# A change to a kernel

A Trainium2 kernel in raw Bass. Each change is traced through the code before it is run; then its result is given, and at the end why.

## The inputs

From the reference program:

~~~python
kernel_name = 'mk_flamingo_gated_d1_seqx_r2_d109e3'
~~~

The reference program's inputs, by name, type and shape:

~~~text
x: float32 [8, 512, 2048]
ctx_4096: float32 [8, 512, 2048]
mask_Bx1x4096_ff1: float32 [8, 1, 2048]
g_xattn: float32 [1]
g_ffn: float32 [1]
L0_xattn_Wq: float32 [256, 512]
L0_xattn_bq: float32 [256]
L0_xattn_Wk: float32 [256, 512]
L0_xattn_bk: float32 [256]
L0_xattn_Wv: float32 [256, 512]
L0_xattn_bv: float32 [256]
L0_xattn_Wo: float32 [512, 256]
L0_xattn_bo: float32 [512]
L0_ffn_W_res: float32 [16, 2048]
L0_ffn_W_pre: float32 [4, 2048]
L0_ffn_W_post: float32 [4, 2048]
L0_ffn_H_res_base: float32 [4, 4]
L0_ffn_H_pre_base: float32 [4]
L0_ffn_H_post_base: float32 [4]
L0_ffn_gate: float32 [1]
L0_ffn_W_branch: float32 [512, 512]
~~~

## The kernel

This version passes the check below. Parts that the changes do not touch are left out, as marked.

~~~python
from contextlib import ExitStack
import concourse.bass as bass
from concourse import mybir
F32 = mybir.dt.float32
BF16 = mybir.dt.bfloat16
ALU = mybir.AluOpType
ACT = mybir.ActivationFunctionType
AX = mybir.AxisListType
P = 128
B, D, S = 8, 512, 2048
W = 128
HEADS, DH = 8, 32
E = HEADS * DH
DT = D // P
ET = E // P
HPT = P // DH
CH = 4 * W
NC = S // CH
WPC = CH // W
UPC = WPC * ET
UNITS = NC * UPC
NG = B * NC
NU = B * UNITS
SCALE = float(DH) ** -0.5
NEG = -float(2 ** 40)
LN_EPS = 1e-5
RMS_EPS = 1.1920929e-07
N = 4
C = S // N
NL = 32
ITERS = 50
TAU = 0.1
RETURN = 25
LG = 4
ROWS = 3 * DH
STACKED = 16 * (6 * HPT + 1)
SC = S // P
SMALL = 7
SCALED = [(it, half) for it in range(1, ITERS) for half in range(2) if half or it not in (1, RETURN + 1)]
HALVES = 2 * (ITERS - 1)
FIRST = -2 * UPC
RING = 4
NORM_AT, HI_X_AT, LOW_X_AT = [2, 3, 4, 5], [3, 4, 5, 6], [4, 5, 6, 7]
HI_CTX_AT, LOW_CTX_AT = [0, 0, 1, 4], [1, 2, 3, 5]
T_AT, LOGITS_AT, SELECT_AT = [1, 3, 4, 4], 5, 6
STAT_B_AT = [2, 4]
STAT_AT = UPC + STAT_B_AT[1]
SOFTMAX_AT = STAT_AT + 4
SINK_AT = SOFTMAX_AT + 5
SINK = [(it, it + 1) for it in range(1, RETURN, 2)] + [(RETURN, None), (None, None)]
SINK += [(it, it + 1) for it in range(RETURN + 1, ITERS, 2)]
RETURN_AT = SINK_AT + SINK.index((RETURN, None))
TILE_AT = [52 + UPC * t for t in range(DT)]
assert SINK_AT + len(SINK) < TILE_AT[0]
LAST = NU + TILE_AT[-1] + UPC + 1
XS = DT * 4
XSN = 4
def chunk_step(g):
    return g // UPC, g % UPC
def at_step(g, lead, table):
    return [((g - r) // UPC - lead, i) for i, r in enumerate(table)
            if (g - r) % UPC == 0 and 0 <= (g - r) // UPC - lead < NG]
def ffn_at(g, e, width=1):
    f = (g - e) // UNITS - 1
    return [f] if (g - e) % UNITS == 0 and 0 <= f < B else []
def tiles_at(g, k):
    return [(f, t) for t in range(DT) for f in ffn_at(g, TILE_AT[t] + k)]
def sink_at(g):
    for f in range(B):
        n = g - UNITS * (f + 1) - SINK_AT
        if 0 <= n < len(SINK):
            return f, SINK[n]
    return None, (None, None)
def stat_steps(b):
    if b == 1:
        return [1 + p for p in range(XS)]
    last = UNITS * (b - 1) + 16
    return [last - UPC * (3 - p // 4) - (p % 4 == 0) for p in range(XS)]
STAT_PIECES = {}
# ... lines 80 to 91 left out
    if 0 <= G - 1 < NG and r in (4, 5):
        made += [("o", G - 1, 2 * (r - 4)), ("o", G - 1, 2 * (r - 4) + 1)]
    if g == -1:
        made.append(("csum", 0, 0))
    return made
BANKED = [x for g in range(FIRST, LAST) for x in banked_at(g)]
PLACE = {x: n for n, x in enumerate(BANKED)}
def bcast(ap, axis, n):
    ap = ap.unsqueeze(axis)
    shape = list(ap.shape)
    shape[axis] = n
    return ap.broadcast_to(shape)
class Chain:
    def __init__(self, eng, sem):
        self.eng, self.sem, self.n = eng, sem, 0
    def link(self, ins):
        self.n += 1
        ins.then_inc(self.sem, 1)
        self.eng.wait_ge(self.sem, self.n)
def program(nc, x, ctx4, mask_bc, mask_t, gates, wq_t, bq, wk_t, bk, wv_t, bv, wo_t, bo, wf_t, base,
            w_branch, ident, stack_i, eye4, out):
    with ExitStack() as ctx:
        def sb(name, shape, dt=F32):
            return ctx.enter_context(nc.sbuf_tensor(name, shape, dt))
        def ps(name):
            return ctx.enter_context(nc.psum_tensor(name, [P, 512], F32))
        def sem(name):
            return ctx.enter_context(nc.semaphore(name))
        x1c = sb("x1c", [P, DT, CH])
        x1t = [sb("x1t_even", [P, S]), sb("x1t_odd", [P, S])]
        x1d = nc.dram_tensor("x1_dram", [B, D, S], F32)
        xs = sb("xs", [P, XSN, 512])
        xc = sb("xc", [P, DT, CH])
        ctx_raw = sb("ctx_raw", [P, DT, CH])
        ctx_hl = sb("ctx_hl", [P, 2, DT, CH], BF16)
        x_hl = sb("x_hl", [P, 2, 2, DT, CH], BF16)
        q_hl = sb("q_hl", [P, 2, ET, CH], BF16)
        k_hl = sb("k_hl", [P, 2, ET, CH], BF16)
        q_st = sb("q_st", [P, 2, ET, HPT, CH], BF16)
        k_st = sb("k_st", [P, 2, ET, HPT, CH], BF16)
        v_t = sb("v_t", [P, 2, WPC, E])
        probs = sb("probs", [P, 2, HPT * W])
        o_sb = sb("o_sb", [P, 2, ET, CH])
        g_sb = sb("g_sb", [P, 2, CH])
        maskbc = sb("maskbc", [P, NC, CH])
        neg_row = sb("neg_row", [1, CH], BF16)
        maskt = sb("maskt", [P, 2, S // W])
        key_bias = sb("key_bias", [P, 2, S // W])
        wq = sb("wq", [P, 2, DT, E], BF16)
        wk = sb("wk", [P, 2, DT, E], BF16)
        wv = sb("wv", [P, 2, DT, E], BF16)
        wo = sb("wo", [P, 2, ET, D], BF16)
        w_raw = [x1t[i // 2][:, i % 2 * (S // 2):(i % 2 + 1) * (S // 2)] for i in range(4)]
        wb = sb("wb", [P, C // P, C])
        wf = sb("wf", [P, SC, NL])
        bq_sb = sb("bq_sb", [P, ET])
        bk_sb = sb("bk_sb", [P, ET])
        bv_sb = sb("bv_sb", [P, ET])
        bo_sb = sb("bo_sb", [P, DT])
        base_sb = sb("base_sb", [P, NL])
        id_sb = sb("id_sb", [P, P])
        id_bf = sb("id_bf", [P, P], BF16)
        sti = sb("sti", [P, NL])
        eye_sb = sb("eye_sb", [P, N * N])
        eye_g = sb("eye_g", [P, N * N])
        gate_sb = sb("gate_sb", [P, 3])
        gt = sb("gt", [P, 8])
        ones = sb("ones", [P, P])
        spare = sb("spare", [P, 1])
        csum = sb("csum", [P, NL])
        bn_a = sb("bn_a", [P, DT, 4, 6])
        mv_a = sb("mv_a", [P, DT, 2])
        ra = sb("ra", [P, 5, DT])
        negm = sb("negm", [P, 2, HPT], BF16)
        lnden = sb("lnden", [P, 2, P])
        rden = sb("rden", [P, 2, P])
        bn_b = sb("bn_b", [P, DT, 4, 6])
        mv_b = sb("mv_b", [P, DT, 2])
        rb = sb("rb", [P, 2, 8, DT])
        logit = sb("logit", [P, DT, NL])
        soft = sb("soft", [P, DT, 2, N])
        smx = sb("smx", [P, DT * N])
        sln = sb("sln", [P, DT * N])
        sln_a = sb("sln_a", [P, DT * N])
        zl = sb("zl", [P, DT, N, N])
        ke = sb("ke", [P, DT, N, N])
        kp = sb("kp", [P, DT, N, N])
        sa = sb("sa", [P, DT, N])
        sv = sb("sv", [P, DT, N])
        ssum = sb("ssum", [P, DT * N])
        cmat = sb("cmat", [P, 2, DT, N, N])
        ccon = sb("ccon", [P, 2, DT, N])
        pre = sb("pre", [P, 2, DT, N])
        post = sb("post", [P, 2, DT, N])
        xt = sb("xt", [P, LG, 512])
        lgs = sb("lgs", [P, NC, 512])
        xpre = sb("xpre", [P, C])
        xpt = sb("xpt", [P, C])
        otile = sb("otile", [P, N, C])
        pool_ps = [ps(f"pr{i}") for i in range(RING)]
        s_ps = ps("s_ps")
        st_ps = ps("st_ps")
        av_ps = ps("av_ps")
        f1 = ps("f1")
        def bank(what):
            return pool_ps[PLACE[what] % RING]
        wq_loaded = sem("wq_loaded")
        wk_loaded = sem("wk_loaded")
        wv_loaded = sem("wv_loaded")
        wo_loaded = sem("wo_loaded")
        small_loaded = sem("small_loaded")
        ffn_loaded = sem("ffn_loaded")
        xs_loaded = [sem(f"xs_loaded{i}") for i in range(XSN)]
        xs_taken = sem("xs_taken")
        xc_loaded = sem("xc_loaded")
        ctx_loaded = sem("ctx_loaded")
        mask_loaded = [sem(f"mask_loaded{i}") for i in range(NC)]
        maskt_loaded = [sem(f"maskt_loaded{i}") for i in range(2)]
        stack_loaded = [sem(f"stack_loaded{i}") for i in range(2)]
        negrow_ready = sem("negrow_ready")
        w_hi = sem("w_hi")
        w_split = sem("w_split")
        wo_scaled = sem("wo_scaled")
        ctx_hi = sem("ctx_hi")
        ctx_split = sem("ctx_split")
        x_norm = sem("x_norm")
        x_hi = sem("x_hi")
        x_split = sem("x_split")
        qk_hi = sem("qk_hi")
        qk_ready = sem("qk_ready")
        v_ready = sem("v_ready")
        wo_read = sem("wo_read")
        t_copied = sem("t_copied")
        sel_read = sem("sel_read")
        xt_copied = sem("xt_copied")
        csum_read = sem("csum_read")
        bank_full = sem("bank_full")
        zeroed = sem("zeroed")
        consts_ready = sem("consts_ready")
        gates_act = sem("gates_act")
        mv_a_ready = sem("mv_a_ready")
        mv_b_ready = sem("mv_b_ready")
        rb_ready = sem("rb_ready")
        rs_req = sem("rs_req")
        rs_done = sem("rs_done")
        var_ready = sem("var_ready")
        pool_chain = sem("pool_chain")
        rs_act = sem("rs_act")
        xstat_ready = sem("xstat_ready")
        s_full = sem("s_full")
        max_done = sem("max_done")
        st_full = sem("st_full")
        exp_done = sem("exp_done")
        av_full = sem("av_full")
        ln_done = sem("ln_done")
        rden_done = sem("rden_done")
        o_done = sem("o_done")
        gelu_made = sem("gelu_made")
        gelu_hi = sem("gelu_hi")
        gelu_done = sem("gelu_done")
        x1_added = [sem(f"x1_added{i}") for i in range(2)]
        x1_stored = sem("x1_stored")
        x1t_loaded = [sem(f"x1t_loaded{i}") for i in range(2)]
        scale_made = sem("scale_made")
        kp_made = sem("kp_made")
        bias_ready = sem("bias_ready")
        lg_copied = sem("lg_copied")
        small_req = sem("small_req")
        small_done = sem("small_done")
        xp_first = sem("xp_first")
        xpre_ready = sem("xpre_ready")
        y_full = sem("y_full")
        y_read = sem("y_read")
        coef_ready = sem("coef_ready")
        acc_ready = sem("acc_ready")
        out_ready = sem("out_ready")
        out_stored = [sem(f"out_stored{i}") for i in range(2)]
        dve_setup = sem("dve_setup")
        dve_att = sem("dve_att")
        dve_ffn = sem("dve_ffn")
        xr = x.rearrange("b (t p) s -> b p t s", p=P)
        cr = ctx4.rearrange("b (t p) s -> b p t s", p=P)
        outr = out.rearrange("b (t p) s -> b t p s", p=P)
        x1dr = x1d.rearrange("b (t p) s -> b p t s", p=P)
        SMALL_LOADS = [(bq_sb[:], bq), (bk_sb[:], bk), (bv_sb[:], bv), (bo_sb[:], bo), (base_sb[:], base),
                       (id_sb[:], ident), (sti[:], stack_i), (eye_sb[:], eye4), (gate_sb[:], gates)]
        block = ctx.enter_context(nc.Block())
        def cols(G):
            return slice(G % NC * CH, (G % NC + 1) * CH)
        def o_part(G, et, m):
            both = o_sb[:, G % 2, et, :].bitcast(BF16)
            return both[:, m * CH:(m + 1) * CH]
        def place(k):
            G, r = divmod(k, UPC)
            return G, r // ET, r % ET
        @block.sync
        def _(sp):
            def load_xc(G):
                sp.dma_start(xc[:], xr[G // NC, :, :, cols(G)]).then_inc(xc_loaded, 16)
            def load_ctx(G):
                sp.dma_start(ctx_raw[:], cr[G // NC, :, :, cols(G)]).then_inc(ctx_loaded, 16)
            def load_mask(G):
                sp.dma_start(maskbc[:, G % NC, :], mask_bc[G // NC:G // NC + 1, cols(G)].broadcast_to([P, CH])
                             ).then_inc(mask_loaded[G % NC], 16)
            def load_maskt(b):
                sp.dma_start(maskt[:, b % 2, :], mask_t[b]).then_inc(maskt_loaded[b % 2], 16)
            def load_xs(b, p):
                q = XS * b + p
                if q >= XSN:
                    sp.wait_ge(xs_taken, q - XSN + 1)
                t, j = divmod(p, 4)
                sp.dma_start(xs[:, q % XSN, :], xr[b, :, t, j * 512:(j + 1) * 512]).then_inc(xs_loaded[q % XSN], 16)
            def store_x1(H):
                for i in range(2):
                    sp.wait_ge(x1_added[i], 16 * (H + 1))
                sp.dma_start(x1dr[H // NC, :, :, cols(H)], x1c[:]).then_inc(x1_stored, 16)
            def load_x1t(f, t):
                n = DT * f + t
                sp.wait_ge(x1_stored, 16 * NC * (f + 1))
                if n >= 2:
                    sp.wait_ge(out_ready, 2 * (n - 1))
                sp.dma_start(x1t[n % 2][:], x1dr[f, :, t, :]).then_inc(x1t_loaded[n % 2], 16)
            def stack(G, dst, blocks):
                for r, (src, part) in enumerate(blocks):
                    for h in range(HPT):
                        sp.dma_start(dst[r * DH:(r + 1) * DH, G % 2, :, h, :],
                                     src[h * DH:(h + 1) * DH, part, :, :]).then_inc(stack_loaded[G % 2], 16)
            def load_w(i, src, loaded):
                sp.dma_start(w_raw[i].rearrange("p (t e) -> p t e", t=src.shape[0] // P),
                             src.rearrange("(t p) e -> p t e", p=P)).then_inc(loaded, 16)
            for p in range(XSN):
                load_xs(0, p)
            load_w(0, wq_t, wq_loaded)
            load_w(1, wk_t, wk_loaded)
            for p in range(XSN, XS):
                load_xs(0, p)
            for dst, src in SMALL_LOADS:
                sp.dma_start(dst, src).then_inc(small_loaded, 16)
            load_xc(0)
            for G in range(NC - 1):
# ... lines 332 to 339 left out
            for g in range(FIRST, LAST):
# ... lines 341 to 365 left out
                        sp.wait_ge(wo_read, DT * G)
                    load_mask(G + 3)
                if u == UPC + 6 and g >= 0 and b + 2 < B:
                    sp.wait_ge(bias_ready, b + 1)
                    load_maskt(b + 2)
        @block.gpsimd
        def _(pool):
            def norm_x(G, t):
                if t == 0:
                    pool.wait_ge(xc_loaded, 16 * (G + 1))
                    pool.wait_ge(xstat_ready, G // NC + 1)
                nc.gpsimd.tensor_scalar(xc[:, t, :], xc[:, t, :], ra[:, 2, t:t + 1], ra[:, 4, t:t + 1],
                                        ALU.mult, ALU.add).then_inc(x_norm, 1)
            def split_x(G, t):
                pool.wait_ge(x_norm, DT * G + t + 1)
                pool.wait_ge(x_hi, DT * G + t + 1)
                nc.gpsimd.tensor_tensor(x_hl[:, G % 2, 1, t, :], xc[:, t, :], x_hl[:, G % 2, 0, t, :], ALU.subtract
                                        ).then_inc(x_split, 1)
            def split_ctx(G, t):
                pool.wait_ge(ctx_hi, DT * G + t + 1)
                ins = nc.gpsimd.tensor_tensor(ctx_hl[:, 1, t, :], ctx_raw[:, t, :], ctx_hl[:, 0, t, :], ALU.subtract)
                if t == DT - 1:
                    ins.then_inc(ctx_split, 1)
            def add_x(G, h):
                pool.wait_ge(wo_read, DT * G + 2 * h + 2)
                if G:
                    pool.wait_ge(x1_added[h], 16 * G)
                b = G // NC
                pool.dma_start(x1c[:, 2 * h:2 * h + 2, :], xr[b, :, 2 * h:2 * h + 2, cols(G)],
                               accum_op=ALU.add).then_inc(x1_added[h], 16)
            def store(f, t, pair):
                pool.wait_ge(out_ready, f * (2 * DT) + 2 * t + pair + 1)
                half = slice(2 * pair * C, 2 * (pair + 1) * C)
                pool.dma_start(outr[f, t, :, half], otile[:, 2 * pair:2 * pair + 2, :].rearrange("p n c -> p (n c)")
                               ).then_inc(out_stored[pair], 16)
            cp = Chain(pool, pool_chain)
            def newton(r, guess, value, work):
                cp.link(nc.gpsimd.tensor_tensor(work, guess, guess, ALU.mult))
                cp.link(nc.gpsimd.tensor_tensor(work, work, value, ALU.mult))
                cp.link(nc.gpsimd.tensor_scalar(work, work, -0.5, 1.5, ALU.mult, ALU.add))
                cp.link(nc.gpsimd.tensor_tensor(r, guess, work, ALU.mult))
            def variance(b):
                pool.wait_ge(mv_a_ready, b + 1)
                nc.gpsimd.tensor_scalar(ra[:, 0, :], mv_a[:, :, 1], LN_EPS, None, ALU.add).then_inc(var_ready, 1)
            def xstat(b):
                pool.wait_ge(var_ready, b + 1)
                pool.wait_ge(rs_act, 2 * b + 2)
                newton(ra[:, 2, :], ra[:, 3, :], ra[:, 0, :], ra[:, 1, :])
                cp.link(nc.gpsimd.tensor_tensor(ra[:, 4, :], mv_a[:, :, 0], ra[:, 2, :], ALU.mult))
                nc.gpsimd.tensor_scalar(ra[:, 4, :], ra[:, 4, :], -1.0, None, ALU.mult).then_inc(xstat_ready, 1)
            def stat_b(f, part):
                r = rb[:, f % 2]
                if part == 0:
                    pool.wait_ge(mv_b_ready, f + 1)
                    cp.link(nc.gpsimd.tensor_scalar(r[:, 7, :], mv_b[:, :, 0], -1.0, None, ALU.mult))
                    nc.gpsimd.tensor_scalar(r[:, 0, :], mv_b[:, :, 1], LN_EPS, None, ALU.add).then_inc(rs_req, 1)
                elif part == 1:
                    pool.wait_ge(rs_req, 2 * f + 1)
                    pool.wait_ge(rs_done, 4 * f + 2)
                    newton(r[:, 3, :], r[:, 2, :], r[:, 0, :], r[:, 1, :])
                    cp.link(nc.gpsimd.tensor_tensor(r[:, 6, :], r[:, 7, :], r[:, 3, :], ALU.mult))
                    cp.link(nc.gpsimd.tensor_tensor(r[:, 4, :], r[:, 3, :], r[:, 3, :], ALU.mult))
                    cp.link(nc.gpsimd.tensor_tensor(r[:, 4, :], r[:, 4, :], mv_b[:, :, 1], ALU.mult))
                    nc.gpsimd.tensor_scalar(r[:, 4, :], r[:, 4, :], RMS_EPS, None, ALU.add).then_inc(rs_req, 1)
                else:
                    pool.wait_ge(rs_req, 2 * f + 2)
                    pool.wait_ge(rs_done, 4 * f + 4)
                    newton(r[:, 5, :], r[:, 2, :], r[:, 4, :], r[:, 1, :])
                    nc.gpsimd.tensor_tensor(r[:, 5, :], r[:, 5, :], r[:, 3, :], ALU.mult).then_inc(rb_ready, 1)
            def scale(f, it, half):
                pool.wait_ge(scale_made, HALVES * f + 2 * (it - 1) + half)
                v = bcast(sa[:], 3, N) if half else bcast(sv[:], 2, N)
                nc.gpsimd.tensor_tensor(kp[:], ke[:], v, ALU.mult).then_inc(kp_made, 1)
            def scale_at(f, its, part):
                it, half = its[part // 2], part % 2
                if (it, half) in SCALED:
                    scale(f, it, half)
            pool.memset(q_st[ROWS:ROWS + 1], 1.0).then_inc(zeroed, 1)
            pool.wait_ge(zeroed, 1)
            variance(0)
            xstat(0)
            for g in range(FIRST, LAST):
                G, r = chunk_step(g)
                b, u = divmod(g, UNITS)
                f, its = sink_at(g)
                scale_at(f, its, 0)
                if g >= 0 and u == 17 and b + 1 < B:
                    variance(b + 1)
                if g >= 0 and u == 18 and b + 1 < B:
                    xstat(b + 1)
                for part in range(3):
                    for ready in ffn_at(g, STAT_AT + 1 + part):
                        stat_b(ready, part)
                for H, t in at_step(g, -2, NORM_AT):
                    norm_x(H, t)
                scale_at(f, its, 1)
                for H, t in at_step(g, -1, LOW_CTX_AT):
                    split_ctx(H, t)
                scale_at(f, its, 2)
                for H, t in at_step(g, -2, LOW_X_AT):
                    split_x(H, t)
                scale_at(f, its, 3)
                if 0 <= G - 1 < NG and r in (6, 7):
                    add_x(G - 1, r - 6)
                for done, t in tiles_at(g, 4):
                    store(done, t, 0)
                for done, t in tiles_at(g, 8):
                    store(done, t, 1)
            for pair in range(2):
                pool.wait_ge(out_stored[pair], 16 * DT * B)
        @block.tensor
        def _(pe):
            PARTS = ((0, 0), (0, 1), (1, 0))
            def bank_free(what):
                n = PLACE[what]
                if n < RING:
                    return
                kind, c, i = BANKED[n - RING]
                if kind == "q":
                    pe.wait_ge(qk_ready, 4 * c + i + 1)
                elif kind == "k":
                    pe.wait_ge(qk_ready, 4 * c + 2 + i + 1)
                elif kind == "v":
                    pe.wait_ge(v_ready, 2 * c + i + 1)
                elif kind == "o":
                    pe.wait_ge(wo_read, DT * c + i + 1)
                elif kind == "t":
                    pe.wait_ge(t_copied, LG * c + i + 1)
                elif kind == "lg":
                    pe.wait_ge(lg_copied, c + 1)
                elif kind == "sel":
                    pe.wait_ge(sel_read, c + 1)
                elif kind == "pre":
                    pe.wait_ge(xt_copied, DT * c + i + 1)
                else:
                    pe.wait_ge(csum_read, 1)
            def project_x(what):
                kind, G, i = what
                w = {"q": wq, "k": wk}[kind]
                if i == 0 and kind == "q":
                    pe.wait_ge(x_split, DT * (G + 1))
                if G == 0 and i == 0:
                    pe.wait_ge(w_split, 1 if kind == "q" else 2)
                for t in range(DT):
                    for a, m in PARTS:
                        ins = nc.tensor.matmul(bank(what)[:], w[:, a, t, i * P:(i + 1) * P], x_hl[:, G % 2, m, t, :],
                                               start=(t == 0 and a + m == 0), stop=(t == DT - 1 and a == 1))
                ins.then_inc(bank_full, 1)
            def project_ctx(what):
                kind, G, i = what
                if i == 0:
                    pe.wait_ge(ctx_split, G + 1)
                if G == 0 and i == 0:
                    pe.wait_ge(w_split, 3)
                for j in range(2):
                    win = slice((2 * i + j) * W, (2 * i + j + 1) * W)
                    for t in range(DT):
                        for a, m in PARTS:
                            ins = nc.tensor.matmul(bank(what)[:, j * E:(j + 1) * E], ctx_hl[:, a, t, win],
                                                   wv[:, m, t, :],
                                                   start=(t == 0 and a + m == 0), stop=(t == DT - 1 and a == 1))
                ins.then_inc(bank_full, 1)
            def output(what):
                kind, G, t = what
                if t == 0:
                    pe.wait_ge(gelu_done, ET * (G + 1))
                if t == 0 and G == 0:
                    pe.wait_ge(w_split, 4)
                for et in range(ET):
                    for a, m in PARTS:
                        ins = nc.tensor.matmul(bank(what)[:], wo[:, a, et, t * P:(t + 1) * P], o_part(G, et, m),
                                               start=(et == 0 and a + m == 0), stop=(et == ET - 1 and a == 1))
                ins.then_inc(bank_full, 1)
            def sum_w(what):
                pe.wait_ge(ffn_loaded, 32)
                pe.wait_ge(consts_ready, 1)
                for k in range(SC):
                    ins = nc.tensor.matmul(bank(what)[:, 0:NL], ones[:], wf[:, k, :], start=(k == 0),
                                           stop=(k == SC - 1))
                ins.then_inc(bank_full, 1)
            def transpose_x(what):
                kind, H, j = what
                if j == 0:
                    for h in range(2):
                        pe.wait_ge(x1_added[h], 16 * (H + 1))
                if H == 0 and j == 0:
                    pe.wait_ge(small_loaded, 16 * len(SMALL_LOADS))
                for t in range(DT):
                    ins = nc.tensor.transpose(bank(what)[:, t * P:(t + 1) * P], x1c[:, t, j * P:(j + 1) * P], id_sb[:])
                ins.then_inc(bank_full, 1)
            def logits(what):
                kind, H, i = what
                pe.wait_ge(t_copied, LG * (H + 1))
                for j in range(LG):
                    ins = nc.tensor.matmul(bank(what)[j * NL:(j + 1) * NL, :], wf[:, LG * (H % NC) + j, :], xt[:, j, :],
                                           start=True, stop=True)
                ins.then_inc(bank_full, 1)
            def select(what):
                kind, f, i = what
                pe.wait_ge(lg_copied, NC * (f + 1))
                for t in range(DT):
                    for w in range(NC):
                        ins = nc.tensor.matmul(bank(what)[:, t * NL:(t + 1) * NL], lgs[:, w, t * P:(t + 1) * P], sti[:],
                                               start=(w == 0), stop=(w == NC - 1))
                ins.then_inc(bank_full, 1)
            def transpose_pre(what):
                kind, f, t = what
                pe.wait_ge(xpre_ready, DT * f + t + 1)
                for j in range(C // P):
                    ins = nc.tensor.transpose(bank(what)[:, j * P:(j + 1) * P], xpre[:, j * P:(j + 1) * P], id_sb[:])
                ins.then_inc(bank_full, 1)
# ... lines 577 to 618 left out
            def branch(f, t):
                pe.wait_ge(xt_copied, DT * f + t + 1)
                if f or t:
                    pe.wait_ge(y_read, DT * f + t)
                for j in range(C // P):
                    ins = nc.tensor.matmul(f1[:], xpt[:, j * P:(j + 1) * P], wb[:, j, :],
                                           start=(j == 0), stop=(j == C // P - 1))
                ins.then_inc(y_full, 1)
            for g in range(FIRST, LAST):
# ... lines 628 to 633 left out
                for what in banked_at(g):
                    bank_free(what)
                    if what[0] in "qk":
                        project_x(what)
                    elif what[0] == "v":
                        project_ctx(what)
                    elif what[0] == "o":
                        output(what)
                    elif what[0] == "t":
                        transpose_x(what)
                    elif what[0] == "lg":
                        logits(what)
                    elif what[0] == "sel":
                        select(what)
                    elif what[0] == "pre":
                        transpose_pre(what)
                    else:
                        sum_w(what)
                for f, t in tiles_at(g, 0):
                    branch(f, t)
        @block.scalar
        def _(act):
            def hi_ctx(G, t):
                if t == 0:
                    act.wait_ge(ctx_loaded, 16 * (G + 1))
                    if G:
                        act.wait_ge(bank_full, PLACE["v", G - 1, 1] + 1)
                nc.scalar.activation(ctx_hl[:, 0, t, :], ctx_raw[:, t, :], ACT.Copy).then_inc(ctx_hi, 1)
            def hi_x(G, t):
                act.wait_ge(x_norm, DT * G + t + 1)
                if t == 0 and G >= 2:
                    act.wait_ge(bank_full, PLACE["k", G - 2, 1] + 1)
                nc.scalar.activation(x_hl[:, G % 2, 0, t, :], xc[:, t, :], ACT.Copy).then_inc(x_hi, 1)
            def xstat(b):
                act.wait_ge(var_ready, b + 1)
                nc.scalar.activation(ra[:, 1, :], ra[:, 0, :], ACT.Ln).then_inc(rs_act, 1)
                act.wait_ge(rs_act, 2 * b + 1)
                nc.scalar.activation(ra[:, 3, :], ra[:, 1, :], ACT.Exp, scale=-0.5).then_inc(rs_act, 1)
            def read_qk(what):
                kind, G, i = what
                act.wait_ge(bank_full, PLACE[what] + 1)
                if i == 0 and kind == "q" and G:
                    act.wait_ge(stack_loaded[(G - 1) % 2], STACKED * ((G - 1) // 2 + 1))
                dst, bias = {"q": (q_hl, bq_sb), "k": (k_hl, bk_sb)}[kind]
                nc.scalar.activation(dst[:, 0, i, :], bank(what)[:], ACT.Identity, bias=bias[:, i:i + 1]
                                     ).then_inc(qk_hi, 1)
            def read_v(what):
                kind, G, i = what
                act.wait_ge(bank_full, PLACE[what] + 1)
                if i == 0 and G >= 2:
                    act.wait_ge(av_full, UPC * (G - 1))
                nc.scalar.activation(v_t[:, G % 2, 2 * i:2 * i + 2, :].rearrange("p w e -> p (w e)"), bank(what)[:],
                                     ACT.Copy).then_inc(v_ready, 1)
            def exp_scores(k):
                b, w = divmod(k // ET, S // W)
                if k % UNITS == 0:
                    act.wait_ge(bias_ready, b + 1)
                act.wait_ge(st_full, k + 1)
                if k >= 2:
                    act.wait_ge(av_full, k - 1)
                nc.scalar.activation(probs[:, k % 2, :], st_ps[:], ACT.Exp,
                                     bias=key_bias[:, b % 2, w:w + 1], scale=SCALE).then_inc(exp_done, 1)
            def inverse_den(k):
                act.wait_ge(av_full, k + 1)
                if k >= 2:
                    act.wait_ge(o_done, k - 1)
                nc.scalar.activation(lnden[:, k % 2, :], av_ps[:, W:2 * W], ACT.Ln).then_inc(ln_done, 1)
                act.wait_ge(ln_done, k + 1)
                nc.scalar.activation(rden[:, k % 2, :], lnden[:, k % 2, :], ACT.Exp, scale=-1.0
                                     ).then_inc(rden_done, 1)
            def gelu(G):
                nc.scalar.preload_act_table_set("gelu_and_others")
                act.wait_ge(o_done, UPC * (G + 1))
                for et in range(ET):
                    if G:
                        act.wait_ge(gelu_done, ET * (G - 1) + et + 1)
                    nc.scalar.activation(g_sb[:, et, :], o_sb[:, G % 2, et, :], ACT.Gelu,
                                         bias=bv_sb[:, et:et + 1]).then_inc(gelu_made, 1)
                nc.scalar.preload_act_table_set("natural_log_exp_and_others")
            def hi_gelu(G):
                for et in range(ET):
                    act.wait_ge(gelu_made, ET * G + et + 1)
                    nc.scalar.activation(o_part(G, et, 0), g_sb[:, et, :], ACT.Copy).then_inc(gelu_hi, 1)
            def copy_t(what):
                kind, H, j = what
                act.wait_ge(bank_full, PLACE[what] + 1)
                if j == 0 and H:
                    act.wait_ge(bank_full, PLACE["lg", H - 1, 0] + 1)
                nc.scalar.activation(xt[:, j, :], bank(what)[:], ACT.Copy).then_inc(t_copied, 1)
            def copy_lg(what):
                kind, H, i = what
                act.wait_ge(bank_full, PLACE[what] + 1)
                if H >= NC and H % NC == 0:
                    act.wait_ge(bank_full, PLACE["sel", H // NC - 1, 0] + 1)
                nc.scalar.activation(lgs[:, H % NC, :], bank(what)[:], ACT.Copy).then_inc(lg_copied, 1)
            def inverse_roots(f, n):
                r = rb[:, f % 2]
                act.wait_ge(rs_req, 2 * f + n + 1)
                nc.scalar.activation(r[:, 1, :], r[:, 4 * n, :], ACT.Ln).then_inc(rs_done, 1)
                act.wait_ge(rs_done, 4 * f + 2 * n + 1)
                nc.scalar.activation(r[:, 2, :], r[:, 1, :], ACT.Exp, scale=-0.5).then_inc(rs_done, 1)
            def answer(f, n):
# ... lines 736 to 738 left out
                if n in (0, 2, 4, 6):
                    ins = nc.scalar.activation(ke[:], zl[:], ACT.Exp)
                elif n in (1, 3):
                    ins = nc.scalar.activation(sln[:], ssum[:], ACT.Ln)
                else:
                    nc.scalar.activation(sln_a[:], sa[:].rearrange("p t i -> p (t i)"), ACT.Ln)
                    ins = nc.scalar.activation(sln[:], sv[:].rearrange("p t i -> p (t i)"), ACT.Ln)
                ins.then_inc(small_done, 1)
            def first_products(f, t):
                n = DT * f + t
                act.wait_ge(x1t_loaded[n % 2], 16 * (n // 2 + 1))
                if t == 0:
                    act.wait_ge(coef_ready, 2 * f + 1)
                if n:
                    f0, t0 = divmod(n - 1, DT)
                    act.wait_ge(bank_full, PLACE["pre", f0, t0] + 1)
                nc.scalar.activation(xpre[:], x1t[n % 2][:, 0:C], ACT.Identity, bias=rb[:, f % 2, 6, t:t + 1],
                                     scale=pre[:, f % 2, t, 0:1]).then_inc(xp_first, 1)
            def copy_pre(what):
                kind, f, t = what
                act.wait_ge(bank_full, PLACE[what] + 1)
                if f or t:
                    act.wait_ge(y_full, DT * f + t)
                nc.scalar.activation(xpt[:], bank(what)[:], ACT.Copy).then_inc(xt_copied, 1)
            def first_out(f, t, pair):
                n = DT * f + t
                if t == 0 and pair == 0:
                    act.wait_ge(coef_ready, 2 * f + 2)
                if n:
                    act.wait_ge(out_stored[pair], 16 * n)
                for i in range(2 * pair, 2 * pair + 2):
                    nc.scalar.activation(otile[:, i, :], x1t[n % 2][:, 0:C], ACT.Identity,
                                         bias=ccon[:, f % 2, t, i:i + 1],
                                         scale=cmat[:, f % 2, t, i, 0:1]).then_inc(acc_ready, 1)
            def w_parts(i, dst, loaded):
                if i < 3:
                    act.wait_ge(loaded, 16)
                else:
                    act.wait_ge(wo_scaled, 1)
                nc.scalar.activation(dst[:, 0].rearrange("p t e -> p (t e)"), w_raw[i], ACT.Copy).then_inc(w_hi, 1)
            w_parts(0, wq, wq_loaded)
            w_parts(1, wk, wk_loaded)
# ... lines 781 to 786 left out
            for g in range(FIRST, LAST):
# ... lines 788 to 795 left out
                for what in banked_at(g):
                    if what[0] in "qk":
                        read_qk(what)
                    elif what[0] == "v":
                        read_v(what)
                    elif what[0] == "t":
                        copy_t(what)
                    elif what[0] == "lg":
                        copy_lg(what)
                    elif what[0] == "pre":
                        copy_pre(what)
                for H, t in at_step(g, -1, HI_CTX_AT):
# ... lines 808 to 834 left out
        def _(dve):
            cs = Chain(dve, dve_setup)
            cf = Chain(dve, dve_ffn)
            def stat_piece(b, p):
                q = XS * b + p
                dve.wait_ge(xs_loaded[q % XSN], 16 * (q // XSN + 1))
                nc.vector.bn_stats(bn_a[:, p // 4, p % 4, :], xs[:, q % XSN, :]).then_inc(xs_taken, 1)
            def variance(b):
                dve.wait_ge(xs_taken, XS * (b + 1))
                nc.vector.memset(spare[:, 0:1], 0.0)
                for t in range(DT):
                    ins = nc.vector.bn_aggr(mv_a[:, t, :], bn_a[:, t].rearrange("p j s -> p (j s)"))
                ins.then_inc(mv_a_ready, 1)
            def low_qk(what):
                kind, G, i = what
                m = 4 * G + 2 * "qk".index(kind) + i
                dve.wait_ge(qk_hi, m + 1)
                dst, bias = {"q": (q_hl, bq_sb), "k": (k_hl, bk_sb)}[kind]
                nc.vector.scalar_tensor_tensor(out=dst[:, 1, i, :], in0=bank(what)[:], scalar=bias[:, i:i + 1],
                                               in1=dst[:, 0, i, :], op0=ALU.add, op1=ALU.subtract
                                               ).then_inc(qk_ready, 1)
            def bias_row(b):
                dve.wait_ge(maskt_loaded[b % 2], 16 * (b // 2 + 1))
                nc.vector.tensor_scalar(key_bias[:, b % 2, :], maskt[:, b % 2, :], 0.0, NEG * SCALE,
                                        ALU.is_le, ALU.mult).then_inc(bias_ready, 1)
            def mask_row(G):
                dve.wait_ge(mask_loaded[G % NC], 16 * (G // NC + 1))
                if G:
                    dve.wait_ge(stack_loaded[(G - 1) % 2], STACKED * ((G - 1) // 2 + 1))
                nc.vector.tensor_scalar(neg_row[:], maskbc[0:1, G % NC, :], 0.0, NEG, ALU.is_le, ALU.mult
                                        ).then_inc(negrow_ready, 1)
            def maximum(k):
                dve.wait_ge(s_full, k + 1)
                if k >= 2:
                    dve.wait_ge(st_full, k - 1)
                nc.vector.tensor_reduce(negm[:, k % 2, :], s_ps[:].rearrange("p (h j) -> p h j", h=HPT),
                                        AX.X, ALU.max, negate=True).then_inc(max_done, 1)
            def divide(k):
                G, w, et = place(k)
                dve.wait_ge(rden_done, k + 1)
                if k % UPC == 0 and G >= 2:
                    dve.wait_ge(bank_full, PLACE["o", G - 2, DT - 1] + 1)
                nc.vector.tensor_tensor(o_sb[:, G % 2, et, w * W:(w + 1) * W], av_ps[:, 0:W], rden[:, k % 2, :],
                                        ALU.mult).then_inc(o_done, 1)
            def read_wo(what):
                kind, G, t = what
                dve.wait_ge(bank_full, PLACE[what] + 1)
                if t == 0 and G:
                    dve.wait_ge(x1_stored, 16 * G)
                    dve.wait_ge(bank_full, PLACE["t", G - 1, LG - 1] + 1)
                nc.vector.scalar_tensor_tensor(out=x1c[:, t, :], in0=bank(what)[:],
                                               scalar=bo_sb[:, t:t + 1], in1=maskbc[:, G % NC, :],
                                               op0=ALU.add, op1=ALU.mult).then_inc(wo_read, 1)
            def low_gelu(G, et):
                n = ET * G + et
                dve.wait_ge(gelu_hi, n + 1)
                nc.vector.tensor_tensor(o_part(G, et, 1), g_sb[:, et, :], o_part(G, et, 0), ALU.subtract
                                        ).then_inc(gelu_done, 1)
            small = [0]
            def ask(ins):
                small[0] += 1
                ins.then_inc(small_req, 1)
            def answered():
                dve.wait_ge(small_done, small[0])
            def stat_b(G, h):
                f, w = divmod(G, NC)
                dve.wait_ge(x1_added[h], 16 * (G + 1))
                for t in (2 * h, 2 * h + 1):
                    ins = nc.vector.bn_stats(bn_b[:, t, w, :], x1c[:, t, :])
                if w == NC - 1:
                    cf.link(ins)
            def stat_finish(f):
                nc.vector.memset(spare[:, 0:1], 0.0)
                for t in range(DT):
                    ins = nc.vector.bn_aggr(mv_b[:, t, :], bn_b[:, t].rearrange("p j s -> p (j s)"))
                ins.then_inc(mv_b_ready, 1)
            l_t = sln[:].rearrange("p (t i) -> p t i", t=DT)
            la_t = sln_a[:].rearrange("p (t i) -> p t i", t=DT)
            kcol = ke[:].rearrange("p t i j -> p t j i")
            zcol = zl[:].rearrange("p t i j -> p t j i")
            s_t = ssum[:].rearrange("p (t i) -> p t i", t=DT)
            m_t = smx[:].rearrange("p (t i) -> p t i", t=DT)
            def over_j(v):
                return bcast(v, 3, N)
            def over_i(v):
                return bcast(v, 2, N)
            lpp = logit[:, :, N * N:N * N + 2 * N].rearrange("p t (k n) -> p t k n", k=2)
            m8 = kp[:].rearrange("p t i j -> p (t i j)")[:, 0:2 * DT].rearrange("p (t k) -> p t k", t=DT)
            def logits(f):
                what = ("sel", f, 0)
                dve.wait_ge(bank_full, PLACE[what] + 1)
                dve.wait_ge(rs_req, 2 * f + 1)
                for t in range(DT):
                    ins = nc.vector.scalar_tensor_tensor(out=logit[:, t, :], in0=csum[:],
                                                         scalar=rb[:, f % 2, 7, t:t + 1],
                                                         in1=bank(what)[:, t * NL:(t + 1) * NL],
                                                         op0=ALU.mult, op1=ALU.add)
                ins.then_inc(sel_read, 1)
            def softmax_first(f):
                dve.wait_ge(sel_read, f + 1)
                dve.wait_ge(rb_ready, f + 1)
                for t in range(DT):
                    ins = nc.vector.scalar_tensor_tensor(out=logit[:, t, :], in0=logit[:, t, :],
                                                         scalar=rb[:, f % 2, 5, t:t + 1], in1=base_sb[:],
                                                         op0=ALU.mult, op1=ALU.add)
                cf.link(ins)
                nc.vector.tensor_reduce(m8, lpp, AX.X, ALU.max)
                cf.link(nc.vector.tensor_scalar(zl[:].rearrange("p t i j -> p t (i j)"), logit[:, :, 0:N * N],
                                                1.0 / TAU, None, ALU.mult))
                cf.link(nc.vector.tensor_reduce(m_t, zl[:], AX.X, ALU.max))
                nc.vector.tensor_tensor(soft[:], lpp, bcast(m8, 3, N), ALU.subtract)
                ask(nc.vector.tensor_tensor(zl[:], zl[:], over_j(m_t), ALU.subtract))
            def softmax_last(f):
                answered()
                ask(nc.vector.tensor_reduce(s_t, ke[:], AX.X, ALU.add))
                cf.link(nc.vector.tensor_reduce(m8, soft[:], AX.X, ALU.add))
                cf.link(nc.vector.reciprocal(m8, m8))
                cf.link(nc.vector.tensor_tensor(soft[:], soft[:], bcast(m8, 3, N), ALU.mult))
                nc.vector.tensor_tensor(pre[:, f % 2], soft[:, :, 0, :], bcast(rb[:, f % 2, 3, :], 2, N), ALU.mult
                                        ).then_inc(coef_ready, 1)
                cf.link(nc.vector.tensor_scalar(post[:, f % 2], soft[:, :, 1, :], gt[:, 1:2], None, ALU.mult))
            def columns_first(f):
                answered()
                cf.link(nc.vector.tensor_tensor(zl[:], zl[:], over_j(l_t), ALU.subtract))
                cf.link(nc.vector.tensor_reduce(m_t, zcol, AX.X, ALU.max))
                ask(nc.vector.tensor_tensor(zcol, zcol, over_j(m_t), ALU.subtract))
            def columns_sum(f):
                answered()
                ask(nc.vector.tensor_reduce(s_t, kcol, AX.X, ALU.add))
            def columns_last(f):
                answered()
                ask(nc.vector.tensor_tensor(zcol, zcol, over_j(l_t), ALU.subtract))
            def return_scales(f):
                answered()
                cf.link(nc.vector.tensor_tensor(zl[:], zl[:], over_i(l_t), ALU.add))
                ask(nc.vector.tensor_tensor(zl[:], zl[:], over_j(la_t), ALU.add))
            def half_iteration(f, it, half):
                if (it, half) in SCALED:
                    dve.wait_ge(kp_made, len(SCALED) * f + SCALED.index((it, half)) + 1)
                    k = kp[:]
                else:
                    answered()
                    k = ke[:]
                if half:
                    k = k.rearrange("p t i j -> p t j i")
                cf.link(nc.vector.tensor_reduce(s_t, k, AX.X, ALU.add))
                nc.vector.reciprocal((sv if half else sa)[:], s_t).then_inc(scale_made, 1)
                if half and it == RETURN:
                    dve.wait_ge(scale_made, HALVES * f + 2 * it)
                    ask(nc.vector.memset(spare[:, 0:1], 0.0))
                if half and it == ITERS - 1:
                    dve.wait_ge(scale_made, HALVES * (f + 1))
                    coefficients(f)
            def half_at(f, its, part):
                it, half = its[part // 2], part % 2
                if it is not None:
                    half_iteration(f, it, half)
            def coefficients(f):
                cf.link(nc.vector.tensor_tensor(kp[:], ke[:], over_j(sa[:]), ALU.mult))
                cf.link(nc.vector.tensor_tensor(kp[:], kp[:], over_i(sv[:]), ALU.mult))
                flat = kp[:].rearrange("p t i j -> p t (i j)")
                cf.link(nc.vector.tensor_scalar(flat, flat, gt[:, 2:3], None, ALU.mult))
                cf.link(nc.vector.tensor_tensor(flat, flat, bcast(eye_g[:], 1, DT), ALU.add))
                cf.link(nc.vector.tensor_scalar(flat, flat, gt[:, 1:2], None, ALU.mult))
                cf.link(nc.vector.tensor_reduce(s_t, kp[:], AX.X, ALU.add))
                cf.link(nc.vector.tensor_tensor(ccon[:, f % 2], s_t, bcast(rb[:, f % 2, 6, :], 2, N), ALU.mult))
                cf.link(nc.vector.tensor_tensor(flat, flat, bcast(rb[:, f % 2, 3, :], 2, N * N), ALU.mult))
                nc.vector.tensor_tensor(cmat[:, f % 2].rearrange("p t i j -> p t (i j)"), flat, bcast(eye_sb[:], 1, DT),
                                        ALU.add).then_inc(coef_ready, 1)
                dve.wait_ge(coef_ready, 2 * f + 2)
            def make_xpre(f, t):
                x1 = x1t[(DT * f + t) % 2]
                dve.wait_ge(xp_first, DT * f + t + 1)
                for n in range(1, N):
                    ins = nc.vector.scalar_tensor_tensor(out=xpre[:], in0=x1[:, n * C:(n + 1) * C],
                                                         scalar=pre[:, f % 2, t, n:n + 1], in1=xpre[:],
                                                         op0=ALU.mult, op1=ALU.add)
                    if n < N - 1:
                        cf.link(ins)
                ins.then_inc(xpre_ready, 1)
            def add_stream(f, t, pair, j):
                x1 = x1t[(DT * f + t) % 2]
                for i in range(2 * pair, 2 * pair + 2):
                    if j == 1 and pair == 0:
                        dve.wait_ge(acc_ready, (DT * f + t) * N + i + 1)
                    ins = nc.vector.scalar_tensor_tensor(out=otile[:, i, :], in0=x1[:, j * C:(j + 1) * C],
                                                         scalar=cmat[:, f % 2, t, i, j:j + 1], in1=otile[:, i, :],
                                                         op0=ALU.mult, op1=ALU.add)
                if pair and j == N - 1:
                    ins.then_inc(out_ready, 1)
                else:
                    cf.link(ins)
            def add_y(f, t):
                dve.wait_ge(y_full, DT * f + t + 1)
                for i in range(N):
                    if i == 2:
                        dve.wait_ge(acc_ready, (DT * f + t + 1) * N)
                    ins = nc.vector.scalar_tensor_tensor(out=otile[:, i, :], in0=f1[:],
                                                         scalar=post[:, f % 2, t, i:i + 1], in1=otile[:, i, :],
                                                         op0=ALU.mult, op1=ALU.add)
                    if i == 1:
                        ins.then_inc(out_ready, 1)
                ins.then_inc(y_read, 1)
                dve.wait_ge(y_read, DT * f + t + 1)
            def low_w(i, dst):
                dve.wait_ge(w_hi, i + 1)
                nc.vector.tensor_tensor(dst[:, 1].rearrange("p t e -> p (t e)"), w_raw[i],
                                        dst[:, 0].rearrange("p t e -> p (t e)"), ALU.subtract).then_inc(w_split, 1)
            nc.vector.memset(ones[:], 1.0).then_inc(consts_ready, 1)
            for p in range(XS):
                stat_piece(0, p)
                if p == 7:
                    low_w(0, wq)
                if p == 11:
                    low_w(1, wk)
            variance(0)
            dve.wait_ge(gates_act, 2)
            cs.link(nc.vector.tensor_scalar(gt[:, 5:6], gt[:, 4:5], 1.0, None, ALU.add))
            cs.link(nc.vector.reciprocal(gt[:, 2:3], gt[:, 5:6]))
            cs.link(nc.vector.tensor_scalar(gt[:, 3:4], gt[:, 2:3], -1.0, 1.0, ALU.mult, ALU.add))
            cs.link(nc.vector.tensor_scalar(eye_g[:], eye_sb[:], gt[:, 3:4], None, ALU.mult))
            cs.link(nc.vector.tensor_scalar(bo_sb[:], bo_sb[:], gt[:, 0:1], None, ALU.mult))
            for g in range(FIRST, LAST):
                G, r = chunk_step(g)
                b, u = divmod(g, UNITS)
                f, its = sink_at(g)
                if 0 <= g < NU:
                    maximum(g)
                half_at(f, its, 0)
                for what in banked_at(g - 1):
                    if what[0] in "qk":
                        low_qk(what)
                    elif what[0] == "o":
                        read_wo(what)
                if 0 <= g - 2 < NU:
                    divide(g - 2)
                half_at(f, its, 1)
                for k, pair, j in ((0, 0, 1), (1, 0, 2), (2, 0, 3), (4, 1, 1), (6, 1, 2), (7, 1, 3)):
                    for done, t in tiles_at(g, k):
# ... lines 1074 to 1076 left out
                for done, t in tiles_at(g, -3):
                    make_xpre(done, t)
                half_at(f, its, 2)
                if r == 0 and 0 <= G + 1 < NG and (G + 1) % NC == 0:
                    bias_row((G + 1) // NC)
# ... lines 1082 to 1099 left out
                if g == -1:
                    what = ("csum", 0, 0)
                    dve.wait_ge(bank_full, PLACE[what] + 1)
                    nc.vector.tensor_copy(csum[:], bank(what)[:, 0:NL]).then_inc(csum_read, 1)
                half_at(f, its, 3)
                for ready in ffn_at(g, STAT_AT):
                    stat_finish(ready)
# ... lines 1107 to 1113 left out
_OUTS = [((B, D, S), "float32")]
def kernel(x, ctx_4096, mask_Bx1x4096_ff1, g_xattn, g_ffn, L0_xattn_Wq, L0_xattn_bq, L0_xattn_Wk, L0_xattn_bk,
# ... lines 1116 to 1121 left out
    A = np.asarray
    def rows(v):
        return np.broadcast_to(A(v).reshape(1, -1), (P, A(v).size))
    mask = A(mask_Bx1x4096_ff1)[:, 0, :]
    pad = np.zeros((NL - N * N - 2 * N, S), np.float32)
    ordered = [
# ... lines 1128 to 1134 left out
        A(L0_ffn_W_branch), np.eye(P, dtype=np.float32), np.tile(np.eye(NL, dtype=np.float32), (4, 1)),
        rows(np.eye(N, dtype=np.float32)),
# ... lines 1137 to 1139 left out
    for i, a in enumerate(ordered):
        a = np.ascontiguousarray(a)
        arrays[f"in_{i}_dram"] = a
        args.append(nc.dram_tensor(f"in_{i}_dram", a.shape, _mybir.dt.from_np(a.dtype), kind="ExternalInput").ap())
    for i, (shape, dtype) in enumerate(_OUTS):
        dt = _mybir.dt.from_np(np.dtype(dtype))
        args.append(nc.dram_tensor(f"out_{i}_dram", shape, dt, kind="ExternalOutput").ap())
# ... lines 1147 to 1150 left out
~~~

## The check

Each version is built for the chip and then run in the instruction-level simulator with its race detector on. The run must end, and the outputs must be finite and agree with the reference within bounds. A version can fail by a data race, a semaphore race, a deadlock, NaN or inf, wrong values, a read of memory that it has not written, or a refusal by the build. The simulator fills memory that was never written with NaN and refuses most reads of bytes that still belong to an earlier tile. The race detector takes semaphore waits and drains, with what follows from them, as order. Queue order serves between TensorE's matmuls and transposes, except in the row-tile case below; on another engine it does not order a compute instruction's write after an earlier compute instruction's read, whatever the distance. It also counts as data races, when nothing orders them, two engines on one PSUM bank and 32-partition quadrant, reads included; two matmuls from different row tiles of one tiling mode into one bank and quadrant; and two Pool instructions in which different Q7 cores both read or both write the same 16 partitions, the cores being counted from each operand's start partition. A wait on an engine's compute instruction covers its earlier compute instructions. Most reads of SBUF or PSUM bytes last written under another tensor's name are refused, padding included.

## Change 1, to the kernel above

~~~diff
--- before.py
+++ after.py
@@ -158,6 +158,7 @@
         gt = sb("gt", [P, 8])
         ones = sb("ones", [P, P])
         spare = sb("spare", [P, 1])
+        minus = sb("minus", [P, DT * N])
         csum = sb("csum", [P, NL])
         bn_a = sb("bn_a", [P, DT, 4, 6])
         mv_a = sb("mv_a", [P, DT, 2])
@@ -252,6 +253,7 @@
         x1_added = [sem(f"x1_added{i}") for i in range(2)]
         x1_stored = sem("x1_stored")
         x1t_loaded = [sem(f"x1t_loaded{i}") for i in range(2)]
+        sum_made = sem("sum_made")
         scale_made = sem("scale_made")
         kp_made = sem("kp_made")
         bias_ready = sem("bias_ready")
@@ -432,7 +434,13 @@
                     pool.wait_ge(rs_done, 4 * f + 4)
                     newton(r[:, 5, :], r[:, 2, :], r[:, 4, :], r[:, 1, :])
                     nc.gpsimd.tensor_tensor(r[:, 5, :], r[:, 5, :], r[:, 3, :], ALU.mult).then_inc(rb_ready, 1)
+            def invert(f, it, half):
+                n = HALVES * f + 2 * (it - 1) + half
+                pool.wait_ge(sum_made, n + 1)
+                dst = (sv if half else sa)[:].rearrange("p t i -> p (t i)")
+                nc.gpsimd.tensor_tensor(dst, ssum[:], minus[:], ALU.pow).then_inc(scale_made, 1)
             def scale(f, it, half):
+                invert(f, it if half else it - 1, 1 - half)
                 pool.wait_ge(scale_made, HALVES * f + 2 * (it - 1) + half)
                 v = bcast(sa[:], 3, N) if half else bcast(sv[:], 2, N)
                 nc.gpsimd.tensor_tensor(kp[:], ke[:], v, ALU.mult).then_inc(kp_made, 1)
@@ -440,6 +448,12 @@
                 it, half = its[part // 2], part % 2
                 if (it, half) in SCALED:
                     scale(f, it, half)
+            def invert_last(f, its):
+                if its[0] == RETURN:
+                    invert(f, RETURN, 1)
+                elif its[1] == ITERS - 1:
+                    invert(f, ITERS - 1, 1)
+            pool.memset(minus[:], -1.0)
             pool.memset(q_st[ROWS:ROWS + 1], 1.0).then_inc(zeroed, 1)
             pool.wait_ge(zeroed, 1)
             variance(0)
@@ -465,6 +479,7 @@
                 for H, t in at_step(g, -2, LOW_X_AT):
                     split_x(H, t)
                 scale_at(f, its, 3)
+                invert_last(f, its)
                 if 0 <= G - 1 < NG and r in (6, 7):
                     add_x(G - 1, r - 6)
                 for done, t in tiles_at(g, 4):
@@ -977,8 +992,7 @@
                     k = ke[:]
                 if half:
                     k = k.rearrange("p t i j -> p t j i")
-                cf.link(nc.vector.tensor_reduce(s_t, k, AX.X, ALU.add))
-                nc.vector.reciprocal((sv if half else sa)[:], s_t).then_inc(scale_made, 1)
+                nc.vector.tensor_reduce(s_t, k, AX.X, ALU.add).then_inc(sum_made, 1)
                 if half and it == RETURN:
                     dve.wait_ge(scale_made, HALVES * f + 2 * it)
                     ask(nc.vector.memset(spare[:, 0:1], 0.0))
~~~

### Trace

1. The diff, hunk by hunk.
- Hunk 1: new SBUF tensor `minus`, [128, 16] fp32.
- Hunk 2: new semaphore `sum_made`.
- Hunk 3: new Pool function `invert`: waits `sum_made`, reads `ssum` and `minus`, writes `sa` or `sv` with `ALU.pow`, increments `scale_made`. `scale` calls it first with `(it if half else it - 1, 1 - half)`.
- Hunk 4: `invert_last` for `its[0] == RETURN` and `its[1] == ITERS - 1`; `pool.memset(minus[:], -1.0)`.
- Hunk 5: `invert_last(f, its)` is called after `scale_at(f, its, 3)`.
- Hunk 6: in DVE `half_iteration` the reduce into `s_t` increments `sum_made` instead of `cf.link`; the `reciprocal` and its `scale_made` increment are removed.

2. Is `minus` written before its first read? The memset is followed by `pool.memset(q_st[...]).then_inc(zeroed, 1)` and `pool.wait_ge(zeroed, 1)`. A wait on an engine's compute instruction covers its earlier compute instructions, so `minus` is ordered before every `invert`. The two memsets touch different tensors. Space grows by 64 bytes per partition.

3. Does every half get one invert? HALVES = 98. SCALED leaves out (1,0) and (26,0), so it has 96 entries. `scale(it,1)` inverts (it,0) for it = 1..49: 49 inverts. `scale(it,0)` inverts (it-1,1) for it = 2..49 except 26: that is (1..48, 1) without (25,1), 47 inverts. `invert_last` adds (25,1) and (49,1). The total is 49 + 47 + 2 = 98. SINK holds (1,2)…(23,24), (25,None), (None,None), (26,27)…(48,49); `its[1] == 49` fires on the last entry only. For `(25, None)`, `scale_at` parts 2 and 3 give `it = None`, not in SCALED. Pool order is (1,0), (1,1), (2,0), …, so n rises by one each time.

4. Do the semaphore values match? f = 0: `half_iteration(1,0)` reduces `ke`, `sum_made` = 1. Pool `scale(1,1)` calls `invert(1,0)`, n = 0, waits `sum_made >= 1`, writes `sa`, `scale_made` = 1, then waits `scale_made >= 0 + 0 + 1`, met. `scale(2,0)`: `invert(1,1)`, n = 1, waits `sum_made >= 2`, writes `sv`, `scale_made` = 2, wait 2. Middle: `invert(25,1)`, n = 49, `scale_made` = 50; DVE waits `HALVES * f + 2 * it` = 50. Last: `invert(49,1)`, n = 97, `scale_made` = 98 = `HALVES * (f + 1)`. For f = 1 every value shifts by 98. Each semaphore has one incrementing engine and each wait names one instruction.

5. Can the new waits form a cycle? The chain is reduce, invert, scale, `kp_made`, next reduce. `invert(it,1)` inside `scale(it+1,0)` sits at the point where Pool formerly waited for the DVE reciprocal of the same half. The new direction is DVE waiting on Pool in `dve.wait_ge(scale_made, ...)`. At (25,1) DVE is in `half_at(f, its, 1)` of step g, while Pool reaches `invert_last` only after `split_ctx` and `split_x` of step g. Those wait on `ctx_hi` and `x_hi` from ScalarE, and `norm_x` on DMA and Pool semaphores. ScalarE's step-g work before `hi_ctx`/`hi_x` waits on `bank_full`, which PE frees through `qk_ready` and `wo_read` of earlier banks; DVE runs `banked_at(g - 1)` before `half_at(f, its, 1)`. In ordinary steps DVE's part 3 already depends on Pool passing `split_x` of step g; here DVE stalls earlier, before `make_xpre` and the omitted lines 1082 to 1099. RETURN_AT = 21 + 12 = 33, so r = 33 % 8 = 1: NORM_AT and LOW_X_AT have no entry, LOW_CTX_AT has `split_ctx(H, 0)`, which needs `hi_ctx(H, 0)` from r = 0 of the previous step. No step-g ScalarE work is required. At (49,1) DVE is in part 3 and `invert_last` directly follows `scale_at(f, its, 3)`. The ScalarE step order is partly left out; the printed lines show no cycle.

6. Read of `ssum` by Pool against the next DVE write. After `invert` reads `ssum`, the next reduce into `s_t` waits `kp_made`, incremented by the `scale` that follows that `invert` on Pool; that wait covers it. After `invert(25,1)`, DVE waits `scale_made` = 50 before anything else, which covers the reduce of (26,0). After `invert(49,1)`, the wait for 98 precedes `coefficients`, whose `tensor_reduce(s_t, kp[:])` writes `ssum`. Consecutive DVE reduces into `ssum` are ordered through `sum_made` and then `kp_made` or `scale_made`, which replaces the dropped `cf.link`.

7. Reads of `kp` and `ke` by the reduce against later writes. Pool's write of `kp` in `scale` follows `invert`'s `pool.wait_ge(sum_made, n + 1)`, which names the reduce that read `kp`. `coefficients` writes `kp` after `scale_made` = 98, which follows `sum_made` = 98. ScalarE's rewrite of `ke` after RETURN follows `ask`, issued after the wait for 50. All three close.

8. Writes of `sa`/`sv` on Pool against earlier reads. `scale(it,1)` reads `sa`; the next write of `sa` is `invert(it+1,0)` on the same engine, where queue order does not serve. Chain: `scale(it,1)` increments `kp_made`, DVE waits it and reduces (it,1), `sum_made` rises, and Pool waits it in `invert(it,1)`, before `invert(it+1,0)`. For `sv`: `scale(it,0)` reads it, reduce (it,0) waits `kp_made`, `invert(it,0)` waits that `sum_made`, and `invert(it,1)` writes later. Ordered by semaphores.

9. ScalarE's `Ln` of `sa` and `sv` at answer n = 5. It is requested by `ask(memset(spare))` after `scale_made` = 50, which covers both `invert(25,0)` and `invert(25,1)`; the wait on `small_req` lies in omitted lines 736 to 738. The next write, `invert(26,0)`, waits for reduce (26,0), which follows `answered()`, so the `Ln` has finished. For the next f, `coefficients` reads `sa` and `sv` under `cf.link`, before reduce (1,0) of f + 1.

10. Pool against Pool across Q7 cores. `sa`, `sv`, `ssum`, `minus`, `kp` and `ke` all start at partition 0 with 128 partitions, so core k handles partitions 16k..16k+15 in each instruction. The read of `sa` after `invert` is behind the `scale_made` wait in any case.

11. Is the instruction legal? Operands are fp32 SBUF, shape [128, 16] for `dst`, `ssum` and `minus`; none is in PSUM. The Trainium skill, page "GPSIMD Engine Reference", describes `tensor_tensor` as a Q7 software kernel whose ordinary elementwise path computes in fp32. On whether `pow` is an accepted operation there, the Trainium skill does not say. This stays open as a risk, with no printed line pointing to a refusal.

12. Values. `ssum` holds sums of exponentials times positive scales, so x to the power -1 equals the reciprocal up to rounding. A zero sum would give inf under both forms. Sinkhorn scaling corrects small errors in each scale at the next half.

13. Weighing. Counts, semaphore values and orderings agree on first, middle and last trips. The riskiest new access is Pool's read of `ssum` in `invert(25,1)` and `invert(49,1)` against DVE's next write; it is closed by `dve.wait_ge(scale_made, HALVES * f + 2 * it)` and `dve.wait_ge(scale_made, HALVES * (f + 1))`. The remaining risk is a refusal of `ALU.pow` on GpSimd, possible and not shown. The forecast is a pass.

Verdict before the run: it passes the check (chance of passing: 77 in 100).

### Result

The version failed with a data race.

~~~text
RaceCondition: Serialization hazard (Pool instruction with Q7 core 6 writing SBUF partitions 96-111 then Pool instruction with Q7 core 0 writing SBUF partitions 96-111): the earlier instruction is Pool instruction #5 and engine Pool is only synchronized with Pool instructions through #4 when the current instruction issues; two Q7 cores both reading, or both writing, the same 16 SBUF partitions at the same time can corrupt data and hang the Pool engine (seen on trn2 hardware). Make the Pool engine wait for the earlier instruction's completion before it issues the current one.
Earlier instruction:
I-1607 :  PL Memset out=[dt.float32@minus_set:[[16, 128], [1, 16]]] mode=Const constant=3212836864 
Current instruction:
I-1608 :  PL Memset out=[dt.bfloat16@q_st_set+786432:[[8192, 1], [1, 8192]]] mode=Const constant=16256  update:S[zeroed]++1
~~~

## Trying a fix

The message names two adjacent Pool memsets. Instruction #5, I-1607, writes `minus` from partition 0 over 128 partitions, so Q7 core 6 writes 96-111. I-1608 writes `q_st[ROWS:ROWS + 1]`; ROWS = 3 * 32 = 96, and cores are counted from that start, so core 0 writes partition 96. Pool is synchronized only through #4. The wait on `zeroed` comes after I-1608 and cannot hold it back. The added line `pool.memset(minus[:], -1.0)` set this off: different tensors do not help, because the hazard goes by partitions. A repair can make Pool wait for the first memset before issuing the second. `cp.link` supplies an increment and that wait, with its own count, and leaves `zeroed` alone. The change's other Pool instructions, in `invert`, start every operand at partition 0 and are issued after `pool.wait_ge(zeroed, 1)`, so none needs the same mending.

~~~diff
--- before.py
+++ after.py
@@ -454,5 +454,5 @@
                 elif its[1] == ITERS - 1:
                     invert(f, ITERS - 1, 1)
-            pool.memset(minus[:], -1.0)
+            cp.link(pool.memset(minus[:], -1.0))
             pool.memset(q_st[ROWS:ROWS + 1], 1.0).then_inc(zeroed, 1)
             pool.wait_ge(zeroed, 1)
~~~

The link raises `pool_chain` to 1 and Pool waits for 1 before the `q_st` memset, so cores 6 and 0 no longer overlap. `Chain` counts in the order of the code, so later links wait for values one higher, consistently; the printed code waits on `pool_chain` nowhere else. No space is added. What remains is whether `ALU.pow` on Pool gives the reciprocal in the simulator, and the two new DVE waits on `scale_made`; the orderings around `ssum`, `sa` and `sv` appear closed. Chance of passing: 85 in 100.

The patched version passed the check.

The run confirms the link on the `minus` memset: Pool waits for it before the `q_st` memset issues, and it passed, though not run on a chip. It cures the fault, gives up only the overlap of two setup memsets and keeps the whole change. "the two new DVE waits on `scale_made`" is wrong: both are unchanged lines; what is new is that Pool makes the increments. The passing run also covers `ALU.pow` on Pool.

## Why change 1 failed

The rule that decides the case comes from the check's description: two Pool instructions race, when nothing orders them, if different Q7 cores both write the same 16 partitions, the cores being counted from each operand's start partition. The Trainium skill, page "GPSIMD Engine Reference", states that consecutive Pool instructions are no barrier between cores. Before the change the `q_st` memset had no printed Pool instruction before it, and `pool.wait_ge(zeroed, 1)` after it.

The trace in hindsight. Step 2 named both memsets and said only "The two memsets touch different tensors." That sentence is true, but it does not answer a hazard that goes by partitions. Step 10 applied the rule about cores only to tensors that "all start at partition 0" and left out `q_st[ROWS:ROWS + 1]`, the direct neighbour of the added memset. `ROWS = 3 * DH`, the wait placed after both memsets and the clause on start partitions were all printed.

Step 13 checked the orderings "on first, middle and last trips" and not in the setup lines, so its claim that the remaining risk was a refusal of `ALU.pow` is false. The counts of steps 3 to 5 (98 inverts, `scale_made` 50 and 98, RETURN_AT 33, r = 1) recount correctly. The risk that step 11 left open did not come about: the patched version keeps `ALU.pow` on GpSimd, and it was built and gave values within the bounds.

To carry over. When a Pool compute instruction is added and no wait separates it from another, before or after it, compare the start partitions of what both read and of what both write, even across different tensors. A full-height write beside a write starting at partition 96 puts two Q7 cores on one 16-partition group.
